# A change to a kernel

A Trainium2 kernel in raw Bass. Each change is traced through the code before it is run; then its result is given, and at the end why.

## The inputs

From the reference program:

~~~python
kernel_name = 'mk_decoder_preln_d2_seqx_r8_05be36'
~~~

The reference program's inputs, by name, type and shape:

~~~text
x: float32 [16, 64, 256]
ctx_1024: float32 [16, 64, 128]
mask_BxS2_bf1: bool [16, 64]
L0_attn_W_in: float32 [1280, 256]
L0_attn_W_dt: float32 [512, 128]
L0_attn_b_dt: float32 [512]
L0_attn_conv_w: float32 [512, 1, 4]
L0_attn_conv_b: float32 [512]
L0_attn_A_log: float32 [512, 16]
L0_attn_D_param: float32 [512]
L0_attn_W_out: float32 [256, 512]
L0_xattn_Wq: float32 [256, 2048]
L0_xattn_Wk: float32 [128, 2048]
L0_xattn_Wv: float32 [128, 2048]
L0_xattn_Wo: float32 [2048, 256]
L0_xattn_gq: float32 [128]
L0_xattn_gk: float32 [128]
L0_ffn_w_router: float32 [2, 256]
L0_ffn_w_fc: float32 [2, 1024, 256]
L0_ffn_w_proj: float32 [2, 256, 1024]
L1_attn_Wqkv: float32 [768, 256]
L1_attn_b_qkv: float32 [768]
L1_attn_Wout: float32 [256, 256]
L1_attn_b_out: float32 [256]
L1_xattn_Wq: float32 [256, 2048]
L1_xattn_Wk: float32 [128, 1024]
L1_xattn_Wv: float32 [128, 1024]
L1_xattn_Wo: float32 [2048, 256]
L1_ffn_w_gate: float32 [1024, 256]
L1_ffn_w_up: float32 [1024, 256]
L1_ffn_w_down: float32 [256, 1024]
~~~

## The kernel

This version passes the check below. Parts that the changes do not touch are left out, as marked.

~~~python
from contextlib import ExitStack
import concourse.bass as bass
from concourse import mybir
F32 = mybir.dt.float32
BF16 = mybir.dt.bfloat16
U8 = mybir.dt.uint8
ALU = mybir.AluOpType
ACT = mybir.ActivationFunctionType
AX = mybir.AxisListType
B, S, D = 16, 64, 256
TOK = B * S
NT = TOK // 128
KH = D // 128
HALF = TOK // 2
# ... lines 15 to 17 left out
CD, HD, NH = 128, 128, 16
# ... lines 19 to 31 left out
        self.sem, self.n = sem, 0
# ... lines 33 to 36 left out
def work_turns(order):
    seen, turns = {"act": 0, "dve": 0}, {}
    for w, (job, by) in enumerate(order):
        seen[by] += 1
        turns[job] = (w, by, seen[by])
    return turns
def program(nc, io, out):
    ctx = ExitStack()
    with ctx:
        def sb(name, shape, dt=F32):
            return ctx.enter_context(nc.sbuf_tensor(name, shape, dt))
        sems = {}
        def sem(name):
            if name not in sems:
                sems[name] = ctx.enter_context(nc.semaphore(name))
            return sems[name]
# ... lines 53 to 55 left out
        x = sb("x", [128, NT, D])
        xn = sb("xn", [128, NT, D])
        xnT = sb("xnT", [128, KH, TOK])
        ctxT = sb("ctxT", [128, TOK])
        ctxn = sb("ctxn", [128, NT, CD])
        stats = sb("stats", [128, NT, 6])
        mv = sb("mv", [128, NT, 2])
        rstd = sb("rstd", [128, NT])
# ... lines 64 to 69 left out
        ps = ctx.enter_context(nc.psum_tensor("ps", [128, 8, 512], F32))
        region = {"A": sb("region_a", [128, 48 * 256]), "B": sb("region_b", [128, 48 * 256]),
# ... lines 72 to 74 left out
        def view(name, kb, shape, dt=F32, rows=128):
            size = 4 if dt == F32 else 2 if dt == BF16 else 1
            n = 1
            for d in shape:
                n *= d
            a = int(kb * 256)
            words = n * size // 4
            v = region[name][0:rows, a:a + words]
            if dt != F32:
                v = v.bitcast(dt)
            if len(shape) == 2:
                v = v.rearrange("p (a b) -> p a b", b=shape[1])
            if len(shape) == 3:
                v = v.rearrange("p (a b c) -> p a b c", b=shape[1], c=shape[2])
            return v
# ... lines 90 to 101 left out
        m_rest, m_dtl, m_e, m_ln, m_pos, m_acc = [view("A", 4 * i, [TOK]) for i in range(6)]
        m_below, m_sq, m_poly = m_rest, view("B", 40, [TOK]), view("B", 44, [TOK])
        m_wconv = view("B", 12, [NK, 128])
        m_xs = view("D", 0, [B, S])
        m_da = [view(r, kb, [B, S]) for r, kb in (("C", 0), ("C", 4), ("A", 24))]
# ... lines 107 to 109 left out
        m_delta = [view("C", 48 + 4 * i, [B, S]) for i in range(2)]
        m_du = view("C", 56, [TOK])
        m_braw = view("A", 28, [TOK])
        m_bb = [xn[:, 4 * i:4 * i + 4, :].rearrange("p t n -> p (t n)") for i in range(2)]
        m_zs = view("C", 60, [TOK])
        wq = view("A", 0, [KH, NH * HD])
        wk = view("A", 16, [NH * HD])
        wvT = view("A", 24, [NH, CD])
        wo = view("A", 32, [NH, D])
        wqT1 = view("A", 0, [NH, D])
        wkT1 = view("A", 16, [NKV, CD])
        wvT1 = view("A", 20, [NKV, CD])
        wo1 = view("A", 24, [NH, D])
        wvo = view("C", 0, [NH, D])
        k_sq = view("C", 16, [4, HALF])
        q_sq = view("C", 24, [4, HALF])
        k_T = view("C", 32, [4, HALF])
        k_rn = [view("D", 0, [4, S * 4]), view("B", 32, [4, S * 4])]
        q_rows = view("B", 41, [HALF])
        wqk = view("C", 16, [NH, KH, CD])
        mask_add = view("C", 32, [B // 2, S])
        mask_f = view("C", 36, [B // 2, S])
        q_T = view("C", 40, [4, HALF])
        sm_t = view("C", 48, [B, S])
# ... lines 134 to 139 stand in the diff
        f_neg = [view("C", 32 + 2 * i, [HALF]) for i in range(2)]
        f_leaky = [view("C", 36 + 2 * i, [HALF]) for i in range(2)]
        f_act = [view("C", 40 + 2 * i, [HALF]) for i in range(4)]
        f_router = view("B", 40, [KH, 2])
        a_wqkv = view("B", 32, [KH, 3 * D])
        a_wout = view("B", 38, [KH, D])
        a_bias = view("A", 40, [NH, S])
        a_bv = view("A", 44, [D])
        a_bo = view("A", 45, [D])
        a_qh = [view("C", 8 * i, [KH, TOK]) for i in range(2)]
        a_k = view("C", 16, [KH, TOK])
        a_v = view("C", 24, [NT, D])
        a_t = [view("C", 32 + 4 * i, [4, 4, S]) for i in range(2)]
        a_e = [view("C", 40 + 4 * i, [4, 4, S]) for i in range(2)]
        a_pT = [view("C", 48 + 4 * i, [4, 2, 128]) for i in range(2)]
        a_top = view("C", 56, [4, 4])
        a_den = view("C", 57, [NT, NH])
        a_o = view("B", 24, [NT, D])
        a_oT = view("D", 0, [KH, HALF])
        def a_heads(i):
            return slice(4 * (i % 4), 4 * (i % 4) + 4)
        def ln_bank(ln, g):
            return tiles2(2 + g % 2 if ln == 3 else g)
# ... lines 163 to 167 left out
        t_xr = view("A", 0, [NT, D])
        t_xqT = view("A", 8, [KH, TOK], BF16)
        t_h = [view("A", 12 + 4 * i, [HID]) for i in range(2)]
        t_gate = [view("A", 20 + 4 * i, [HID]) for i in range(2)]
        t_r = [view("A", 28 + 4 * i, [HID]) for i in range(2)]
        t_hqT = [view("A", 36 + 2 * i, [HB, 128], BF16) for i in range(2)]
        t_xsc, t_xrs, t_hsc, t_hrs, t_gsc, t_usc, t_dsc = [small[:, 8 * i:8 * i + 8] for i in (3, 4, 6, 7, 8, 9, 10)]
        magic_col, unmagic_col = small[:, 40:41], small[:, 41:42]
        def tiles2(a):
            return ps[:, a, :].rearrange("p (t n) -> p t n", t=2)
        def xt_bank(g):
            return tiles2(g if g < 2 else 4 + g)
        def pair(a):
            return ps[:, a:a + 2, :].rearrange("p a n -> p (a n)")
# ... lines 182 to 187 left out
        def inputs(u):
            return pair(2 * (u % 2))
# ... lines 190 to 199 left out
        def paired(layer, it):
            return int(layer == 0 and it < 7)
        def head_order(layer):
            order = []
            if layer == 1:
                order += [(("wvo", i, 0), "act") for i in range(NH // 2)]
                order += [(("wqk", i, 0), "act") for i in range(NH // 2)]
            for it in range(8 + 1):
                if it < 8:
                    for a in range(4):
                        order += [(("q", it, a), "act")]
                        if layer == 0:
# ... lines 212 to 214 left out
                    if layer == 0:
                        order += [(("ss", it, 0), "act"), (("ss", it, 1), "act"), (("qr", it, 0), "act")]
                if it >= 1:
                    order += [(("pT", it - 1, c), "dve") for c in range(2)]
                if it < 8 and layer == 0:
                    order += [(("qn", it, 0), "act")]
                if it >= 1:
                    order += [(("o", it - 1, n), "act") for n in range(2 * paired(layer, it - 1), 4)]
            return order
        TURNS = [work_turns(head_order(0)), work_turns(head_order(1))]
        block = ctx.enter_context(nc.Block())
        @block.sync
        def _(sp):
# ... lines 228 to 246 left out
            load(ctxn[:, :, :], io["ctxn"], "ld_x0")
# ... lines 248 to 257 left out
            for u in range(NK * DST):
# ... lines 259 to 273 left out
                if k == NK - 1 and n >= 2 and n < DST - 2:
# ... lines 275 to 277 left out
                    piece = slice(HALF * (n % 4), HALF * (n % 4) + HALF)
# ... lines 279 to 285 left out
            sp.wait_ge(sem("ln_xn"), 2 * NT)
            for name, dst in (("f_router", f_router), ("f_fc", f_fc), ("f_proj", f_proj)):
                load(dst, io[name], "ld_f")
            sp.wait_ge(sem("ln_xn"), 3 * NT)
# ... lines 290 to 302 left out
            for t in range(NT):
                sp.wait_ge(sem("y_done"), t + 1)
                sp.dma_start(out[:, t, :], x[:, t, :]).then_inc(sem("st_out"), 16)
            sp.wait_ge(sem("st_out"), 16 * NT)
        @block.gpsimd
        def _(pool):
# ... lines 309 to 321 left out
            def gate(k):
                pool.wait_ge(sem("m_yd"), k + 1)
                pool.wait_ge(sem("m_zs"), k + 1)
                pool.tensor_tensor(m_u[:, k, :], m_u[:, k, :], m_zs, ALU.mult).then_inc(sem("m_yg"), 1)
            for u in range(NK * DST - 1):
# ... lines 327 to 337 left out
                if n == 4 and k >= 1:
                    gate(k - 1)
# ... lines 340 to 347 left out
            pool.wait_ge(sem("ln_xn"), 4 * NT)
            pool.tensor_tensor(x[:, :, :], x[:, :, :], a_bo.unsqueeze(1).to_broadcast([128, NT, D]), ALU.add)\
# ... lines 350 to 353 left out
            for i in range(3):
                for c in range(4):
                    w = t_w[i][:, HALF * c:HALF * c + HALF]
# ... lines 357 to 360 left out
                    pool.tensor_scalar(t_wq[i][:, HALF * c:HALF * c + HALF], w, MAGIC, None, ALU.subtract)\
                        .then_inc(sem("t_wq"), 1)
        @block.scalar
        def _(act):
# ... lines 365 to 388 left out
            def done(what, k):
                act.wait_ge(sem("m_proj"), proj_no(what, k))
                return pair(proj_pair(what, k))
# ... lines 392 to 419 left out
            def lags(q, parts=range(DCONV)):
                src = done("x", q).rearrange("p (b t) -> p b t", t=S)
                if q:
                    act.wait_ge(sem("m_conv"), 1)
                for lag in parts:
                    rows = slice(32 * lag, 32 * lag + 32)
                    last = act.activation(m_xs[rows, :, lag:], src[rows, :, :S - lag], ACT.Copy)
# ... lines 427 to 434 left out
            act.activation(m_dtl, pair(0), ACT.Copy).then_inc(sem("m_dtl"), 1)
            act.wait_ge(sem("m_proj"), 2)
            part0(pair(2), 64)
# ... lines 438 to 440 left out
            act.activation(m_braw[0:64], pair(2)[0:64], ACT.Copy).then_inc(sem("m_braw"), 1)
# ... lines 442 to 446 left out
            for u in range(NK * DST):
# ... lines 448 to 452 left out
                act.activation(m_da[u % 3][:, :, 1:S], m_delta[k % 2][:, :, 1:S], ACT.Exp,
# ... lines 454 to 485 left out
            def cross(layer, beside):
                turns, tag = TURNS[layer], f"x{layer}"
                filled, freed = sem(tag + "_filled"), sem(tag + "_free_act")
                def bank(job):
                    w = turns[job][0]
                    act.wait_ge(filled, w + 1)
                    return ps[:, 6 + w % 2, :]
                def folded(i):
                    b = bank(("wvo", i, 0))
                    act.activation(wvo[:, 2 * i:2 * i + 2, :].rearrange("p a n -> p (a n)"), b,
                                   ACT.Copy).then_inc(freed, 1)
                if layer == 1:
                    for i in range(NH // 2):
                        folded(i)
                        beside(-1, f"fold {i}")
                    for i in range(NH // 2):
                        b = bank(("wqk", i, 0))
                        act.activation(wqk[:, 2 * i:2 * i + 2].rearrange("p a b c -> p (a b c)"), b,
                                       ACT.Copy).then_inc(freed, 1)
                        beside(-1, f"wqk {i}")
# ... lines 506 to 508 left out
                def queries(it, a):
                    b = bank(("q", it, a))
                    if layer == 0:
# ... lines 512 to 515 left out
                def keys(it, a):
                    b = bank(("k", it, a))
                    act.activation(k_sq[:, a, :], b, ACT.Square)
                    act.activation(k_T[:, a, :], b, ACT.Copy).then_inc(freed, 1)
                def key_norms(it):
                    for c in range(2):
                        b = bank(("ss", it, c))
# ... lines 523 to 526 left out
                        act.wait_ge(freed, turns[("ss", it, c)][2])
                        act.activation(rn, rn, ACT.Exp, scale=-0.5).then_inc(sem("x0_rk"), 1)
                    act.activation(q_rows, bank(("qr", it, 0)), ACT.Copy).then_inc(freed, 1)
                def query_norms(it):
                    b = bank(("qn", it, 0))
                    lnq = small[:, 96:112]
                    act.activation(lnq, b[:, 0:16], ACT.Ln, scale=1.0 / HD, bias=eps_col).then_inc(freed, 1)
                    act.wait_ge(freed, turns[("qn", it, 0)][2])
                    if it >= 1:
                        act.wait_ge(sem("x0_raw"), it)
                    act.activation(small[:, 112:128], lnq, ACT.Exp, scale=-0.5).then_inc(sem("x0_rq"), 1)
                def contexts(it):
                    if paired(layer, it):
                        act.wait_ge(sem(tag + "_c"), it + 1)
# ... lines 541 to 547 stand in the diff
                    for a in range(4):
                        if it < 8:
                            queries(it, a)
                        if it >= 1 and a == 1:
                            exps(it - 1)
                        if it < 8 and layer == 0:
                            keys(it, a)
                            if it < 2:
                                folded(4 * it + a)
                        beside(it, f"head {a}")
                    if it < 8 and layer == 0:
                        key_norms(it)
                        query_norms(it)
                    beside(it, "contexts")
                    if it >= 1:
                        contexts(it - 1)
                    beside(it, "end")
# ... lines 565 to 614 left out
            def projected(n):
                c, half, is_k = n // 4, n // 2 % 2, n % 2
                act.wait_ge(sem("a_proj"), n + 1)
                src, cs = ps[:, 4 + n if n < 4 else 6 + n % 2, :], slice(c * HALF, c * HALF + HALF)
# ... lines 619 to 632 left out
            def a_turned(i):
                if i >= 2:
                    act.wait_ge(sem("a_ctx"), i - 1)
                for c in range(2):
                    act.wait_ge(sem("a_tr"), 2 * i + c + 1)
                    act.activation(a_pT[i % 2][:, 2 * c:2 * c + 2].rearrange("p a b c -> p (a b c)"), ps[:, 6 + c, :],
                                   ACT.Copy).then_inc(sem("a_pT"), 1)
            def a_rows_turned(half):
                for g in range(2):
                    act.wait_ge(sem("a_otr"), 2 * half + g + 1)
                    act.activation(a_oT[:, :, 256 * g:256 * g + 256], tiles2(2 * half + g), ACT.Copy)\
# ... lines 644 to 675 left out
            def last_rstd(g):
                act.wait_ge(sem("ln_var"), 4 * 5 + g + 1)
                r = rstd[:, 2 * g:2 * g + 2]
                after(act.activation(r, mv[:, 2 * g:2 * g + 2, 1], ACT.Ln, bias=eps_col))
                act.activation(r, r, ACT.Exp, scale=-0.5).then_inc(sem("ln_rstd"), 1)
            def rounded_rows(g):
                act.wait_ge(sem("t_xs"), g + 1)
                for t in (2 * g, 2 * g + 1):
                    last = act.activation(t_xr[:, t, :], xn[:, t, :], ACT.Identity, scale=t_xrs[:, t:t + 1],
                                          bias=magic_col)
                last.then_inc(sem("t_xr"), 1)
            def turned_rows(g):
                act.wait_ge(sem("t_xtr"), g + 1)
                act.activation(t_xqT[:, :, 256 * g:256 * g + 256], xt_bank(g), ACT.Identity, bias=unmagic_col)\
                    .then_inc(sem("t_xT"), 1)
            def gated(s):
                act.wait_ge(sem("t_g"), s + 1)
                act.wait_ge(sem("t_sc"), s // 2 + 1)
                if s >= 2:
                    act.wait_ge(sem("t_prod"), s - 1)
                act.activation(t_gate[s % 2], pair(0), ACT.Silu, scale=t_gsc[:, s:s + 1]).then_inc(sem("t_gate"), 1)
            def rounded(t):
                act.wait_ge(sem("t_hr"), t + 1)
                if t >= 2:
                    act.wait_ge(sem("t_htr"), t - 1)
                act.activation(t_r[t % 2], t_h[t % 2], ACT.Identity, scale=t_hrs[:, t:t + 1],
                               bias=magic_col).then_inc(sem("t_round"), 1)
            def turned_products(t):
                act.wait_ge(sem("t_htr"), t + 1)
                if t >= 2:
                    act.wait_ge(sem("t_dn"), t - 1)
                act.activation(t_hqT[t % 2].rearrange("p k n -> p (k n)"), pair(2), ACT.Identity,
                               bias=unmagic_col).then_inc(sem("t_hT"), 1)
            def beside_x1(it, at):
# ... lines 710 to 717 left out
                if (it, at) == (5, "end"):
                    last_rstd(0)
                    last_rstd(1)
                if (it, at) == (6, "head 3"):
                    rounded_rows(0)
                    rounded_rows(1)
                if (it, at) == (7, "head 3"):
                    turned_rows(0)
                    turned_rows(1)
                if (it, at) == (8, "head 3"):
                    gated(0)
                if (it, at) == (8, "contexts"):
                    gated(1)
            cross(1, beside_x1)
            gated(2)
            rounded(0)
            gated(3)
# ... lines 735 to 752 stand in the diff
                    rounded(s - 1)
                turned_products(s - 2)
        @block.tensor
        def _(pe):
            def ln_turn(ln, g):
                pe.wait_ge(sem("ln_xn"), 8 * ln + 2 * g + 2)
                for k in range(KH):
                    for a in range(2):
                        last = pe.transpose(ln_bank(ln, g)[:, k, 128 * a:128 * a + 128],
                                            xn[:, 2 * g + a, 128 * k:128 * k + 128], ident[:, :])
# ... lines 763 to 770 left out
            def project(pair_at, lhs, rows=128, rhs=None, halves=KH, cs=(0, 1)):
                for c in cs:
                    for k in range(halves):
                        last = pe.matmul(ps[0:rows, pair_at + c, :], lhs(k),
                                         (rhs if rhs is not None else xnT[:, k, :])[:, c * HALF:c * HALF + HALF],
# ... lines 776 to 795 left out
            def put_b(u):
# ... lines 797 to 803 left out
                for c in range(2):
                    last = pe.matmul(ps[:, 2 * (u % 2) + c, :], sel_b[:, u % 32, :],
                                     m_sb[:, u // 32, c * HALF:c * HALF + HALF], start=True, stop=True)
                last.then_inc(sem("m_b"), 1)
            def add_state(u):
# ... lines 809 to 814 left out
                for c in range(2):
                    last = pe.matmul(ps[:, 4 + c, :], ident[:, :], m_hc[u % 3][:, c * HALF:c * HALF + HALF],
                                     start=(n == 0), stop=(n == DST - 1))
                last.then_inc(sem("m_y"), 1)
            def out_rows(t, k):
                at = tiles2(6 + t // 2 if t < 4 else t // 2)[:, t % 2, :]
# ... lines 821 to 860 left out
            for c in range(2):
                pe.wait_ge(sem("m_hc_last"), c + 1)
                pe.matmul(ps[:, 4 + c, :], ident[:, :], m_hc[(NK * DST - 1) % 3][:, c * HALF:c * HALF + HALF],
# ... lines 864 to 878 left out
            def cross(layer, beside):
                turns, tag = TURNS[layer], f"x{layer}"
                by_turn = {w: (by, n) for w, by, n in turns.values()}
                pe.wait_ge(sem("ld_" + tag), 64)
                def bank(job):
                    w = turns[job][0]
                    if w >= 2:
                        by, n = by_turn[w - 2]
                        pe.wait_ge(sem(f"{tag}_free_{by}"), n)
                    return ps[:, 6 + w % 2, :]
                filled = sem(tag + "_filled")
                wv_h, wo_h = (wvT, wo) if layer == 0 else (wvT1, wo1)
                def fold(i):
                    b = bank(("wvo", i, 0))
                    for a in range(2):
                        h = 2 * i + a
                        last = pe.matmul(b[:, 256 * a:256 * a + 256], wv_h[:, h if layer == 0 else h // 2, :],
                                         wo_h[:, h, :], start=True, stop=True)
                    last.then_inc(filled, 1)
                if layer == 1:
                    pe.wait_ge(sem("a_pT"), 16)
                    for i in range(NH // 2):
                        fold(i)
                        beside(-1, f"fold {i}")
                    for i in range(NH // 2):
                        b = bank(("wqk", i, 0))
# ... lines 905 to 909 left out
                        last.then_inc(filled, 1)
                def cols(it):
                    return slice(it // 4 * HALF, it // 4 * HALF + HALF)
                def queries(it, a):
                    h = 4 * (it % 4) + a
                    b = bank(("q", it, a))
                    for k in range(KH):
                        w = wq[:, k, HD * h:HD * h + HD] if layer == 0 else wqk[:, h, k, :]
                        last = pe.matmul(b, w, xnT[:, k, cols(it)], start=(k == 0), stop=(k == KH - 1))
                    last.then_inc(filled, 1)
                def keys(it, a):
                    h = 4 * (it % 4) + a
                    pe.matmul(bank(("k", it, a)), wk[:, HD * h:HD * h + HD], ctxT[:, cols(it)],
                              start=True, stop=True).then_inc(filled, 1)
                def key_squares(it):
                    for c in range(2):
                        b = bank(("ss", it, c))
                        pe.wait_ge(sem("x0_free_act"), turns[("k", it, 2 * c + 1)][2])
                        for a in range(2):
                            for r in range(2):
                                sq = k_sq[:, 2 * c + a, :].rearrange("p (j r k) -> p r j k", r=2, k=S)[:, r]
                                last = pe.matmul(b[64 * r:64 * r + 64, 256 * a:256 * a + 256], ones[:, 0:64], sq,
                                                 start=True, stop=True)
                        last.then_inc(filled, 1)
                def query_squares(it):
                    b = bank(("qr", it, 0))
                    for a in range(4):
                        last = pe.matmul(b[32 * a:32 * a + 32, :], ones[:, 0:32], q_sq[:, a, :], start=True, stop=True)
                    last.then_inc(filled, 1)
                def query_norms(it):
                    b = bank(("qn", it, 0))
                    pe.wait_ge(sem("x0_free_act"), turns[("qr", it, 0)][2])
# ... lines 942 to 944 left out
                    last.then_inc(filled, 1)
                def scores(it):
                    pe.wait_ge(sem(tag + "_free_act"), turns[("q", it, 3)][2])
                    if it >= 1:
                        pe.wait_ge(sem("x0_raw" if layer == 0 else "x1_t"), it)
                    elif layer == 1:
                        pe.wait_ge(sem("t_ws"), 1)
                    if it >= 1 and paired(layer, it - 1):
                        pe.wait_ge(sem(tag + "_c_free"), 2 * it)
                    if layer == 0:
                        pe.wait_ge(sem("x0_free_act"), turns[("k", it, 3)][2])
                    for a in range(4):
                        keys_T = k_T[:, a, :] if layer == 0 else ctxT[:, cols(it)]
                        for b in range(B // 2):
                            c = 256 * (a % 2) + S * (b // 2)
                            last = pe.matmul(ps[64 * (b % 2):64 * (b % 2) + 64, 4 + a // 2, c:c + S],
                                             q_T[:, a, S * b:S * b + S], keys_T[:, S * b:S * b + S],
                                             start=True, stop=True)
                    last.then_inc(sem(tag + "_s"), 1)
                def turn_probs(it):
                    pe.wait_ge(sem(tag + "_p"), it + 1)
                    for c in range(2):
                        b = bank(("pT", it, c))
                        for m in range(4):
                            at = 8 * c + 2 * m
# ... lines 970 to 999 stand in the diff
                        last.then_inc(sem(tag + "_out"), 1)
                for it in range(8 + 2):
                    beside(it, "begin")
                    for a in range(4):
                        if it < 8:
                            queries(it, a)
                            if layer == 0:
# ... lines 1007 to 1013 stand in the diff
                        key_squares(it)
                        query_squares(it)
                    beside(it, "turn")
                    if 1 <= it <= 8:
                        turn_probs(it - 1)
                    if it < 8 and layer == 0:
                        query_norms(it)
# ... lines 1021 to 1028 stand in the diff
                if half:
                    pe.wait_ge(sem("f_x"), 1)
                else:
                    pe.wait_ge(sem("ld_f"), 48)
                pe.wait_ge(sem("ln_T"), 4 * 2 + 2 * half + 2)
                for t in range(4):
                    for k in range(KH):
                        at = HALF * half + 128 * t
                        last = pe.matmul(ps[:, 0, 2 * t:2 * t + 2], xnT[:, k, at:at + 128], f_router[:, k, :],
                                         start=(k == 0), stop=(k == KH - 1))
                last.then_inc(sem("f_logit"), 1)
            def hidden(n):
                c, e, hb = n // (2 * HB), n // HB % 2, n % HB
                if n < 2:
                    pe.wait_ge(sem("x0_raw"), 8)
# ... lines 1044 to 1050 left out
                for k in range(KH):
                    last = pe.matmul(ps[:, 4 + n % 4, :], f_fc[:, k, HID * e + 128 * hb:HID * e + 128 * hb + 128],
                                     xnT[:, k, c * HALF:c * HALF + HALF], start=(k == 0), stop=(k == KH - 1))
                last.then_inc(sem("f_h"), 1)
            def expert_out(n):
# ... lines 1056 to 1065 left out
                for t in range(4):
                    last = pe.matmul(tiles2(2 * e + t // 2)[:, t % 2, :], f_act[n % 4][:, 128 * t:128 * t + 128],
# ... lines 1068 to 1070 left out
            def beside_x0(it, at):
# ... lines 1072 to 1083 left out
                if (it, at) == (8, "context"):
# ... lines 1085 to 1092 left out
            def a_project(n):
# ... lines 1094 to 1101 left out
                for k in range(KH):
                    last = pe.matmul(ps[:, 4 + n if n < 4 else 6 + n % 2, :], a_wqkv[:, k, col:col + 128],
                                     xnT[:, k, HALF * c:HALF * c + HALF], start=(k == 0), stop=(k == KH - 1))
                last.then_inc(sem("a_proj"), 1)
            def a_values(half):
                for j in (2 * half, 2 * half + 1):
                    for s in range(2):
                        for r in range(2):
                            b = 4 * j + 2 * r + s
                            for k in range(KH):
                                last = pe.matmul(tiles2(j)[64 * r:64 * r + 64, s, :], xnT[:, k, S * b:S * b + S],
                                                 a_wqkv[:, k, 2 * D:3 * D], start=(k == 0), stop=(k == KH - 1))
                    last.then_inc(sem("a_vproj"), 1)
            def a_scores(i):
# ... lines 1116 to 1122 left out
                for j in range(4):
                    for s in range(2):
                        b = 8 * half + 2 * j + s
                        for e in range(2):
                            for a in range(2):
                                rows, c = slice(64 * (g % 2) + 32 * a, 64 * (g % 2) + 32 * a + 32), 256 * e + S * j
                                last = pe.matmul(ps[64 * s:64 * s + 64, 4 + a, c:c + S],
                                                 a_qh[e][rows, g // 2, S * b:S * b + S],
                                                 a_k[rows, g // 2, S * b:S * b + S], start=True, stop=True)
                last.then_inc(sem("a_s"), 1)
            def a_turn(i):
# ... lines 1134 to 1136 left out
                for c in range(2):
                    for a in range(2):
                        for j in range(2):
                            at = 256 * a + 128 * j
                            last = pe.transpose(ps[:, 6 + c, at:at + 128],
# ... lines 1142 to 1144 left out
            def a_context(i):
# ... lines 1146 to 1148 left out
                for a in range(4):
                    c = HDS * (h0 + a)
                    for j in range(2):
                        for s in range(2):
                            for r in range(2):
                                last = pe.matmul(ps[64 * s:64 * s + 64, 2 * half + r, 256 * j + c:256 * j + c + HDS],
# ... lines 1155 to 1158 left out
            def a_turn_rows(half):
                pe.wait_ge(sem("a_o"), 2 * half + 2)
                for g in (2 * half, 2 * half + 1):
                    for k in range(KH):
                        for a in range(2):
                            last = pe.transpose(tiles2(g)[:, k, 128 * a:128 * a + 128],
                                                a_o[:, 2 * g + a, 128 * k:128 * k + 128], ident[:, :])
                    last.then_inc(sem("a_otr"), 1)
            def a_out(half):
                for g in (2 * half, 2 * half + 1):
                    pe.wait_ge(sem("a_oT"), g + 1)
                    for t in range(2):
                        at = 256 * (g % 2) + 128 * t
                        for k in range(KH):
                            last = pe.matmul(tiles2(g)[:, t, :], a_oT[:, k, at:at + 128], a_wout[:, k, :],
# ... lines 1174 to 1243 left out
            def widen(t, w, at, name):
                for c in range(2):
                    for k in range(KH):
                        last = pe.matmul(ps[:, at + c, :], t_xqT[:, k, 128 * t:128 * t + 128],
                                         w[:, k, 512 * c:512 * c + 512], start=(k == 0), stop=(k == KH - 1))
                last.then_inc(sem(name), 1)
            def gate(s):
                if s == 0:
                    pe.wait_ge(sem("t_wq"), 8)
                    pe.wait_ge(sem("t_xT"), 2)
                else:
                    pe.wait_ge(sem("t_xT"), s // 2 + 1)
                    pe.wait_ge(sem("t_gate"), s)
                widen(s, t_gate_q, 0, "t_g")
            def up(s):
                if s == 0:
                    pe.wait_ge(sem("x1_t"), 8)
                else:
                    pe.wait_ge(sem("t_prod"), s)
                widen(s, t_up_q, 4, "t_u")
            def turn_products(t):
                pe.wait_ge(sem("t_clip"), t + 1)
                if t >= 1:
                    pe.wait_ge(sem("t_hT"), t)
                else:
                    pe.wait_ge(sem("ln_var"), 4 * 5 + 4)
                for k in range(HB):
                    last = pe.transpose(ps[:, 2 + k // 4, 128 * (k % 4):128 * (k % 4) + 128],
                                        t_r[t % 2][:, 128 * k:128 * k + 128], ident[:, :])
                last.then_inc(sem("t_htr"), 1)
            def down(t):
                pe.wait_ge(sem("t_hT"), t + 1)
                if t == 0:
                    pe.wait_ge(sem("t_wq"), 12)
                if t < 2:
                    pe.wait_ge(sem("t_xT"), 3 + t)
                else:
                    pe.wait_ge(sem("y_done"), t - 1)
                for k in range(HB):
                    last = pe.matmul(ps[:, 6 + t % 2, 0:D], t_hqT[t % 2][:, k, :], t_down_q[:, k, :],
                                     start=(k == 0), stop=(k == HB - 1))
                last.then_inc(sem("t_dn"), 1)
            def beside_x1(it, at):
# ... lines 1287 to 1292 left out
                if (it, at) == (0, "head 1"):
                    ln_turn(4, 2)
                    ln_turn(4, 3)
                if (it, at) == (4, "begin"):
                    pe.wait_ge(sem("ln_T"), 4 * 4 + 4)
                if (it, at) == (7, "head 1"):
                    turn_rows(0)
                    turn_rows(1)
                if (it, at) == (8, "begin"):
                    gate(0)
                if (it, at) == (8, "head 1"):
# ... lines 1304 to 1311 stand in the diff
                    up(2)
            pe.wait_ge(sem("t_abs"), 3)
            pe.wait_ge(sem("a_t"), 8)
            pe.matmul(ps[:, 4, 0:3], ones[:, :], small[:, 13:16], start=True, stop=True).then_inc(sem("t_sum"), 1)
            cross(1, beside_x1)
            up(3)
# ... lines 1318 to 1327 stand in the diff
                    gate(s + 1)
                if s <= NT + 1:
                    turn_products(s - 2)
                down(s - 3)
        @block.vector
        def _(dve):
            step = Counted(sem("dve_step"))
            def after(ins):
                step.on(ins)
                dve.wait_ge(step.sem, step.n)
            def ln_add(ln, g, ready=None):
                if ready is not None:
                    dve.wait_ge(ready, g + 1)
                    src = tiles2(6 + g) if ln == 1 and g < 2 else tiles2(g)
                    after(dve.tensor_tensor(x[:, 2 * g:2 * g + 2, :], src, x[:, 2 * g:2 * g + 2, :], ALU.add))
                for t in (2 * g, 2 * g + 1):
                    last = dve.bn_stats(stats[:, t, :], x[:, t, :])
# ... lines 1345 to 1388 left out
            def first_step():
# ... lines 1390 to 1394 left out
                dve.tensor_copy(m_rowsT, pair(proj_pair("C", 0))).then_inc(sem("m_cT"), 1)
# ... lines 1396 to 1405 left out
            def skip(k):
                dve.wait_ge(sem("m_y"), DST * (k + 1))
                dve.scalar_tensor_tensor(out=m_u[:, k, :], in0=m_u[:, k, :], scalar=mpar[:, k, 5:6], in1=pair(4),
                                         op0=ALU.mult, op1=ALU.add).then_inc(sem("m_yd"), 1)
            rest_of(pair(2), 64)
# ... lines 1411 to 1439 left out
            cs = [slice(c * HALF, c * HALF + HALF) for c in range(2)]
# ... lines 1441 to 1447 left out
            for c in range(2):
                dve.wait_ge(sem("m_y_last"), c + 1)
                after(dve.scalar_tensor_tensor(out=m_u[:, k, cs[c]], in0=m_u[:, k, cs[c]], scalar=mpar[:, k, 5:6],
                                               in1=ps[:, 4 + c, :], op0=ALU.mult, op1=ALU.add))
                dve.tensor_tensor(m_u[:, k, cs[c]], m_u[:, k, cs[c]], m_zs[:, cs[c]], ALU.mult)\
                    .then_inc(sem("m_yg_last"), 1)
            def cross(layer, beside):
                turns, tag = TURNS[layer], f"x{layer}"
                filled, freed = sem(tag + "_filled"), sem(tag + "_free_dve")
                def bank(job):
                    w = turns[job][0]
                    dve.wait_ge(filled, w + 1)
                    return ps[:, 6 + w % 2, :]
                top, den = small[:, 128:144], small[:, 144:160]
                def over_keys(col16):
                    return col16.unsqueeze(2).to_broadcast([128, B, S])
                def shift(it):
                    s = pair(4).rearrange("p (a b) -> p a b", b=S)
                    dve.wait_ge(sem(tag + "_s"), it + 1)
                    if layer == 0:
                        dve.wait_ge(sem("x0_rq"), it + 1)
                        dve.tensor_tensor(sm_t, s, over_keys(small[:, 112:128]), ALU.mult)\
                            .then_inc(sem("x0_raw"), 1)
                        dve.wait_ge(sem("x0_raw"), it + 1)
                        dve.wait_ge(sem("x0_rk"), 2 * it + 2)
                        ins = dve.tensor_tensor(sm_t, sm_t, k_rn[it % 2].rearrange("p a (j k) -> p (a j) k", k=S),
                                                ALU.mult)
                    else:
                        by_head = mask_add[:, 4 * (it // 4):4 * (it // 4) + 4, :].unsqueeze(1)
                        ins = dve.scalar_tensor_tensor(out=sm_t.rearrange("p (a j) k -> p a j k", a=4),
                                                       in0=s.rearrange("p (a j) k -> p a j k", a=4), scalar=QSCALE,
                                                       in1=by_head.to_broadcast([128, 4, 4, S]),
# ... lines 1480 to 1484 left out
                def divide(it):
                    dve.wait_ge(sem(tag + "_exp"), it + 1)
                    if layer == 1:
                        by_head = mask_f[:, 4 * (it // 4):4 * (it // 4) + 4, :].unsqueeze(1)
                        e = sm_e.rearrange("p (a j) k -> p a j k", a=4)
                        after(dve.tensor_tensor(e, e, by_head.to_broadcast([128, 4, 4, S]), ALU.mult))
                    after(dve.tensor_reduce(den, sm_e, AX.X, ALU.add))
                    if layer == 1:
# ... lines 1493 to 1495 left out
                for it in range(1, 8 + 1):
                    shift(it - 1)
                    beside(it, "divide")
                    divide(it - 1)
                    beside(it, "turned")
                    for c in range(2):
                        dve.tensor_copy(p_T[:, 2 * c:2 * c + 2, :].rearrange("p a n -> p (a n)"),
                                        bank(("pT", it - 1, c))).then_inc(freed, 1)
                    beside(it, "end")
            lg = ps[:, 0, 0:NT].rearrange("p (t e) -> p t e", e=2)
# ... lines 1506 to 1523 left out
            def leaky(n):
                h = ps[:, 4 + n % 4, :]
# ... lines 1526 to 1530 left out
            def add_expert(done):
                c, e = (done - 1) // 2, (done - 1) % 2
                dve.wait_ge(sem("f_pr"), HB * done)
                for t in range(4):
                    tt = 4 * c + t
                    last = dve.scalar_tensor_tensor(out=x[:, tt, :], in0=tiles2(2 * e + t // 2)[:, t % 2, :],
# ... lines 1537 to 1589 left out
            def a_values(half):
                for j in (2 * half, 2 * half + 1):
                    dve.wait_ge(sem("a_vproj"), j + 1)
                    dve.tensor_tensor(a_v[:, 2 * j:2 * j + 2, :], tiles2(j),
                                      a_bv.unsqueeze(1).to_broadcast([128, 2, D]), ALU.add).then_inc(sem("a_v"), 1)
            def a_shifts(i):
# ... lines 1596 to 1599 left out
                dve.tensor_tensor(t, pair(4).rearrange("p (a b k) -> p a b k", a=4, k=S),
                                  a_bias[:, a_heads(i), :].unsqueeze(2).to_broadcast([128, 4, 4, S]),
# ... lines 1602 to 1604 left out
                dve.tensor_tensor(t, t, a_top.unsqueeze(3).to_broadcast([128, 4, 4, S]),
# ... lines 1606 to 1611 left out
            def a_divide(half):
# ... lines 1613 to 1616 left out
                for r in range(2):
                    for j in range(2):
                        t = 4 * half + 2 * j + r
                        last = dve.tensor_tensor(
                            a_o[:, t, :].rearrange("p (h d) -> p h d", d=HDS),
                            tiles2(2 * half + r)[:, j, :].rearrange("p (h d) -> p h d", d=HDS),
# ... lines 1623 to 1648 left out
            after(dve.tensor_scalar(ws, ps[:, 4, 0:3], 1.0 / (HID * D), EPS, ALU.mult, ALU.add))
# ... lines 1650 to 1662 left out
            def added_rows(g):
                dve.wait_ge(sem("x1_out"), g + 1)
                after(dve.tensor_tensor(x[:, 2 * g:2 * g + 2, :], tiles2(g), x[:, 2 * g:2 * g + 2, :], ALU.add))
                for t in (2 * g, 2 * g + 1):
                    last = dve.bn_stats(stats[:, t, :], x[:, t, :])
                after(last)
                for t in (2 * g, 2 * g + 1):
                    last = dve.bn_aggr(mv[:, t, :], stats[:, t, :])
                last.then_inc(sem("ln_var"), 1)
            def scaled_rows(g):
                c = slice(2 * g, 2 * g + 2)
                dve.wait_ge(sem("ln_rstd"), 4 * 5 + g + 1)
                for t in (2 * g, 2 * g + 1):
                    last = dve.tensor_scalar(xn[:, t, :], x[:, t, :], mv[:, t, 0:1], rstd[:, t:t + 1],
                                             ALU.subtract, ALU.mult)
                after(last)
                after(dve.tensor_reduce(t_xsc[:, c], xn[:, c, :], AX.X, ALU.max, apply_absolute_value=True))
                after(dve.tensor_scalar(t_xsc[:, c], t_xsc[:, c], 1.0 / 127.0, EPS, ALU.mult, ALU.add))
                dve.reciprocal(t_xrs[:, c], t_xsc[:, c]).then_inc(sem("t_xs"), 1)
            def clipped_rows(g):
                c = slice(2 * g, 2 * g + 2)
                dve.tensor_scalar(t_gsc[:, c], t_xsc[:, c], ws[:, 0:1], None, ALU.mult)
                dve.tensor_scalar(t_usc[:, c], t_xsc[:, c], ws[:, 1:2], None, ALU.mult).then_inc(sem("t_sc"), 1)
                dve.wait_ge(sem("t_xr"), g + 1)
                dve.tensor_scalar(t_xr[:, c, :], t_xr[:, c, :], MAGIC + 127.0, MAGIC - 128.0, ALU.min, ALU.max)\
                    .then_inc(sem("t_xc"), 1)
            def product(s):
                h, c = t_h[s % 2], slice(s, s + 1)
                dve.wait_ge(sem("t_sc"), s // 2 + 1)
                dve.wait_ge(sem("t_gate"), s + 1)
                dve.wait_ge(sem("t_u"), s + 1)
                if s >= 2:
                    dve.wait_ge(sem("t_round"), s - 1)
                dve.scalar_tensor_tensor(out=h, in0=pair(4), scalar=t_usc[:, c], in1=t_gate[s % 2],
                                         op0=ALU.mult, op1=ALU.mult).then_inc(sem("t_prod"), 1)
                dve.wait_ge(sem("t_prod"), s + 1)
                after(dve.tensor_reduce(t_hsc[:, c], h, AX.X, ALU.max, apply_absolute_value=True))
                after(dve.tensor_scalar(t_hsc[:, c], t_hsc[:, c], 1.0 / 127.0, EPS, ALU.mult, ALU.add))
                dve.reciprocal(t_hrs[:, c], t_hsc[:, c]).then_inc(sem("t_hr"), 1)
                after(dve.tensor_tensor(t_dsc[:, c], t_hsc[:, c], ws[:, 2:3], ALU.mult))
            def clipped(t):
                dve.wait_ge(sem("t_round"), t + 1)
                dve.tensor_scalar(t_r[t % 2], t_r[t % 2], MAGIC + 127.0, MAGIC - 128.0, ALU.min, ALU.max)\
                    .then_inc(sem("t_clip"), 1)
            def result(t):
                dve.wait_ge(sem("t_dn"), t + 1)
                dve.scalar_tensor_tensor(out=x[:, t, :], in0=ps[:, 6 + t % 2, 0:D], scalar=t_dsc[:, t:t + 1],
                                         in1=x[:, t, :], op0=ALU.mult, op1=ALU.add).then_inc(sem("y_done"), 1)
            def beside_x1(it, at):
                if (it, at) == (5, "end"):
                    added_rows(0)
                    added_rows(1)
                if (it, at) == (6, "divide"):
                    scaled_rows(0)
                    scaled_rows(1)
                if (it, at) == (6, "end"):
                    clipped_rows(0)
                    clipped_rows(1)
# ... lines 1721 to 1746 stand in the diff
        return a.reshape(-1, 128, a.shape[1]).transpose(1, 0, 2)
    def heads(a, n):
        return a.reshape(n, 128, a.shape[1]).transpose(1, 0, 2)
    w = i["L0_attn_W_in"]
    cut = np.cumsum([DI, DXB, DXB, DI])
    z, xb, bm, cm, dt = np.split(w, cut, axis=0)
    def grouped(a):
        return a.reshape((NK, 8, DST) + a.shape[1:]).swapaxes(1, 2).reshape(a.shape)
    cm = grouped(cm)
    z = grouped(z)
    xb = np.broadcast_to(xb.reshape(2, 1, 32, D), (2, DCONV, 32, D)).reshape(2 * 128, D)
# ... lines 1758 to 1770 left out
    ctxn = ctx.reshape(4, 2, 2, S, CD).transpose(1, 3, 0, 2, 4).reshape(128, NT, CD)
    row = np.arange(96)[:, None] % 32
    sel_b = np.repeat((row == np.arange(32)[None, :])[:, :, None], 128, axis=2)
    pos = np.arange(1 - S, 1)
    slope = 0.5 ** (np.arange(1, NH + 1) * (8.0 / NH))
    causal = np.arange(S)[None, None, :] <= (np.arange(128) % S)[:, None, None]
# ... lines 1777 to 1780 left out
    r = {
        "x": i["x"].reshape(NT, 128, D).transpose(1, 0, 2),
        "ctxT": ctx.reshape(TOK, CD).T, "ctxn": ctxn,
# ... lines 1784 to 1806 left out
def kernel(**inputs):
# ... lines 1808 to 1815 left out
    out = nc.dram_tensor("out_x", (128, NT, D), F32, kind="ExternalOutput").ap()
    program(nc, io, out)
    got = run_bass_kernel_spmd(nc, [arrays], core_ids=[0]).results[0]["out_x"]
    return np.ascontiguousarray(np.asarray(got).transpose(1, 0, 2)).reshape(B, S, D)
~~~

## The check

Each version is built for the chip and then run in the instruction-level simulator with its race detector on. The run must end, and the outputs must be finite and agree with the reference within bounds. A version can fail by a data race, a semaphore race, a deadlock, NaN or inf, wrong values, a read of memory that it has not written, or a refusal by the build. The simulator fills memory that was never written with NaN and refuses most reads of bytes that still belong to an earlier tile.

## Change 1, to the kernel above

~~~diff
--- before.py
+++ after.py
@@ -134,6 +134,7 @@
         sm_e = view("C", 52, [B, S])
         mask_u8 = view("C", 60, [B, S], U8)
         o_T = view("C", 56, [4, HALF])
+        o_Ts = [[o_T, o_T], [o_T, view("A", 40, [4, HALF])]]
         p_T = view("B", 44, [4, 256])
         f_fc = view("B", 0, [KH, 2 * HID])
         f_proj = view("B", 16, [2 * HB, D])
@@ -541,7 +542,7 @@
                     for n in range(4):
                         own = paired(layer, it) and n < 2
                         b = ps[:, 4 + n, :] if own else bank(("o", it, n))
-                        act.activation(o_T.rearrange("p a (t s n) -> p t s a n", s=2, n=S)[:, n],
+                        act.activation(o_Ts[layer][it % 2].rearrange("p a (t s n) -> p t s a n", s=2, n=S)[:, n],
                                        b.rearrange("p (s a n) -> p s a n", s=2, a=4), ACT.Copy)\
                             .then_inc(sem(tag + "_c_free") if own else freed, 1)
                 for it in range(8 + 1):
@@ -735,18 +736,21 @@
             exp_tables()
             last_rstd(2)
             rounded(1)
+            rounded_rows(2)
+            last_rstd(3)
             turned_products(0)
-            last_rstd(3)
-            rounded_rows(2)
             rounded(2)
+            turned_rows(2)
+            gated(4)
             turned_products(1)
             rounded_rows(3)
-            turned_rows(2)
-            gated(4)
             rounded(3)
             turned_products(2)
+            gated(5)
             turned_rows(3)
-            for s in range(5, NT + 2):
+            rounded(4)
+            turned_products(3)
+            for s in range(6, NT + 2):
                 if s < NT:
                     gated(s)
                 if s <= NT:
@@ -970,30 +974,28 @@
                             last = pe.transpose(b[:, 128 * m:128 * m + 128],
                                                 sm_t[:, at:at + 2, :].rearrange("p a b -> p (a b)"), ident[:, :])
                         last.then_inc(filled, 1)
-                def context(it):
-                    pe.wait_ge(sem(tag + "_free_dve"), turns[("pT", it, 1)][2])
-                    if paired(layer, it):
-                        pe.wait_ge(sem("x0_raw"), it + 1)
-                    def half_batch(b, r, m, s):
-                        mov = p_T[64 * r:64 * r + 64, :, 128 * m + S * s:128 * m + S * s + S]
-                        return pe.matmul(b.rearrange("p (s a q) -> p s a q", s=2, a=4)[:, s],
-                                         ctxn[64 * r:64 * r + 64, 4 * (it // 4) + 2 * m + s, :], mov,
-                                         start=True, stop=True)
-                    for m in range(2):
-                        own = paired(layer, it) and m == 0
-                        banks = [ps[:, 4 + r, :] if own else bank(("o", it, 2 * m + r)) for r in range(2)]
-                        for s in range(2):
-                            for r in range(2):
-                                last = half_batch(banks[r], r, m, s)
-                                if s and not own:
-                                    last.then_inc(filled, 1)
-                        if own:
-                            last.then_inc(sem(tag + "_c"), 1)
+                def context(it, m):
+                    if m == 0:
+                        pe.wait_ge(sem(tag + "_free_dve"), turns[("pT", it, 1)][2])
+                        if paired(layer, it):
+                            pe.wait_ge(sem("x0_raw"), it + 1)
+                    own = paired(layer, it) and m == 0
+                    banks = [ps[:, 4 + r, :] if own else bank(("o", it, 2 * m + r)) for r in range(2)]
+                    for s in range(2):
+                        for r in range(2):
+                            mov = p_T[64 * r:64 * r + 64, :, 128 * m + S * s:128 * m + S * s + S]
+                            last = pe.matmul(banks[r].rearrange("p (s a q) -> p s a q", s=2, a=4)[:, s],
+                                             ctxn[64 * r:64 * r + 64, 4 * (it // 4) + 2 * m + s, :], mov,
+                                             start=True, stop=True)
+                            if s and not own:
+                                last.then_inc(filled, 1)
+                    if own:
+                        last.then_inc(sem(tag + "_c"), 1)
                 def project_out(it, t):
                     if t == 0:
                         pe.wait_ge(sem(tag + "_free_act"), turns[("o", it, 3)][2])
                     for a in range(4):
-                        last = pe.matmul(tiles2(2 * (it // 4) + t // 2)[:, t % 2, :], o_T[:, a, 128 * t:128 * t + 128],
+                        last = pe.matmul(tiles2(2 * (it // 4) + t // 2)[:, t % 2, :], o_Ts[layer][it % 2][:, a, 128 * t:128 * t + 128],
                                          wvo[:, 4 * (it % 4) + a, :], start=(it % 4 == 0 and a == 0 and t % 2 == 0),
                                          stop=(it % 4 == 3 and a == 3), skip_group_check=True)
                     if t % 2 and it % 4 == 3:
@@ -1007,7 +1009,7 @@
                                 keys(it, a)
                                 if it < 2:
                                     fold(4 * it + a)
-                        if it >= 2:
+                        if it >= 2 and (layer == 0 or it >= 8 or a < 2):
                             project_out(it - 2, a)
                         beside(it, f"head {a}")
                     if it < 8 and layer == 0:
@@ -1021,8 +1023,13 @@
                     if it < 8 and layer == 1:
                         scores(it)
                     beside(it, "context")
-                    if 1 <= it <= 8:
-                        context(it - 1)
+                    for m in range(2):
+                        if 1 <= it <= 8:
+                            context(it - 1, m)
+                        if layer == 1 and 2 <= it < 8:
+                            project_out(it - 2, 2 + m)
+                        if m == 0:
+                            beside(it, "pair")
                     if it < 8 and layer == 0:
                         scores(it)
             def route(half):
@@ -1304,8 +1311,9 @@
                     up(0)
                 if (it, at) == (8, "context"):
                     gate(1)
+                if (it, at) == (8, "pair"):
+                    up(1)
                 if (it, at) == (9, "begin"):
-                    up(1)
                     gate(2)
                 if (it, at) == (9, "head 1"):
                     gate(3)
@@ -1318,10 +1326,14 @@
             turn_products(0)
             turn_rows(2)
             turn_products(1)
+            gate(4)
+            up(4)
             down(0)
-            gate(4)
+            gate(5)
+            turn_products(2)
+            down(1)
             turn_rows(3)
-            for s in range(4, NT + 3):
+            for s in range(5, NT + 3):
                 if s < NT:
                     up(s)
                 if s + 1 < NT:
@@ -1721,26 +1733,27 @@
             cross(1, beside_x1)
             product(0)
             product(1)
+            added_rows(2)
             clipped(0)
-            added_rows(2)
             product(2)
+            scaled_rows(2)
+            added_rows(3)
             clipped(1)
-            added_rows(3)
-            scaled_rows(2)
+            clipped_rows(2)
             product(3)
-            clipped_rows(2)
             scaled_rows(3)
             clipped(2)
+            product(4)
             clipped_rows(3)
-            for s in range(4, NT + 3):
+            clipped(3)
+            result(0)
+            result(1)
+            for s in range(5, NT + 3):
                 if s < NT:
                     product(s)
                 if s <= NT:
                     clipped(s - 1)
-                if s == 4:
-                    result(0)
-                if s >= 4:
-                    result(s - 3)
+                result(s - 3)
 def layouts(i):
     import numpy as np
     def kparts(a):
~~~

### Trace

1. Hunks in order.
   - Views: `o_Ts` is added; layer 1's odd buffer is `view("A", 40, [4, HALF])`, 2048 words, A 40 to 48 KiB.
   - ACT `contexts`: writes `o_Ts[layer][it % 2]`.
   - ACT tail: reorders `rounded_rows`, `last_rstd`, `turned_rows`, `gated`, `rounded`, `turned_products`; its loop now starts at 6.
   - PE `context(it, m)`: split per m (banks 4 to 7; `filled`, `_c`). `project_out` reads `o_Ts`.
   - PE loop: layer 1's `project_out(it-2, 2)` and `(it-2, 3)` move between and after the context halves for it 2 to 7, with a new "pair" hook.
   - PE `beside_x1`: `up(1)` moves from (9, "begin") to (8, "pair").
   - PE tail: `gate(4)`, `up(4)`, `down(0)`, `gate(5)`, `turn_products(2)`, `down(1)`, `turn_rows(3)`, then a loop from 5.
   - DVE tail: reordered, with `product(4)`, `clipped(3)`, `result(0)`, `result(1)` hoisted and the loop from 5.

2. Does the new A view fit, and whose bytes are these? Region A has 48 * 256 words, so 40 + 8 = 48 KiB fits exactly. `wo` (32 to 48), `a_bias` (40 to 44), `a_bv` (44) and `a_bo` (45) lie there. The first write is ACT `contexts(1)` in layer 1. It waits on `filled` from `context(1, ...)`, which waits on DVE's p_T copies, issued after `a_shifts` and `a_values` in DVE's program. Pool's read of `a_bo` updates x ahead of the attention output; its increment is on a line left out. `t_hqT` ends at A 40 and `wo1` ends at 40. The views on lines 163 to 167 are left out, so nothing is claimed about them. No conflict is visible.

3. Can `contexts(it-1)` overwrite a buffer still being read? For it=4, ACT writes `o_Ts[1][1]` for iteration 3. Its previous reader is `project_out(1, 0..3)`, issued by PE in it=3: t=0,1 in the head loop, t=2,3 with the context halves. ACT waits on `filled` from `context(3, ...)`, a later PE matmul. The Trainium skill's TensorE page states that matmuls complete in program order, so that count covers the read. At it=8 `project_out(6, 0..3)` reads buffer 0 while iteration 7 writes buffer 1, last read in it=7. At it=9 `project_out(7, ...)` reads buffer 1 after its t=0 wait on `("o", 7, 3)`. These accesses are ordered.

4. Does the bank sequence still match `head_order`? For layer 1, per iteration, that list has q0..q3, then pT 0,1, then o 0..3. PE now calls `bank(("o", it, 0))` and 1 in m=0, 2 and 3 in m=1, with only fixed-bank work between. The sequence is unchanged. In layer 0, `own` still covers m=0 and the `_c` increment still follows the last matmul. `x1_out` reaches 2 after `project_out(3, 3)` at it=5; DVE's (5, "end") comes after its copies for iteration 4, which are what `context(4, ...)` needs, so no cycle forms there.

5. Does `up(1)` at (8, "pair") close a cycle? It waits for `t_prod` 1 from `product(0)`, which needs `t_gate` 1 (ACT at (8, "head 3")), `t_u` 1 (`up(0)` at (8, "head 1")) and `t_sc` 1. DVE first finishes the p_T copies for 7, filled by `turn_probs(7)` earlier in the same PE iteration. All of these precede the hook, so it passes.

6. Tail, first trips.
   - PE (9): `gate(2)` needs `t_gate` 2; `gate(3)` needs `t_gate` 3 from `gated(2)`; `up(2)` needs `t_prod` 2.
   - DVE: `product(0)`, `product(1)`, `added_rows(2)` (`x1_out` 3), `clipped(0)` after `rounded(0)`, `product(2)`.
   - PE `up(3)` needs `t_prod` 3 and is released.
   - ACT: `gated(3)`, `last_rstd(2)` (`ln_var` 23), `rounded(1)`, then `rounded_rows(2)` waiting for `t_xs` 3 from DVE `scaled_rows(2)`, which needs `ln_rstd` 23, just given. `last_rstd(3)` needs `ln_var` 24 from `added_rows(3)`, next on DVE.
   - DVE goes on through `clipped(1)`, `clipped_rows(2)` (`t_sc` 3), `product(3)` and `scaled_rows(3)`.

7. Tail, middle. PE `turn_products(0)` needs `t_clip` 1 and `ln_var` 24: met. ACT `turned_products(0)` gives `t_hT` 1, and `rounded(2)` gives `t_round` 3. PE `turn_rows(2)` (body left out) feeds ACT `turned_rows(2)`, which waits for `t_xtr` 3 and raises `t_xT` to 3. `turn_products(1)` has `t_clip` 2 and `t_hT` 1. `gate(4)` needs `t_xT` 3 and `t_gate` 4: met. `up(4)` needs `t_prod` 4: met. `down(0)` needs `t_hT` 1, `t_wq` 12 and `t_xT` 3 + 0 = 3: met. `gate(5)` needs `t_xT` 3 and `t_gate` 5 from `gated(4)`: met. `turn_products(2)` needs `t_clip` 3 and `t_hT` 2: met by `clipped(2)` and `turned_products(1)`.

8. PE `down(1)`: can its waits be met? `pe.wait_ge(sem("t_hT"), t + 1)` asks 2: met. Then `if t < 2: pe.wait_ge(sem("t_xT"), 3 + t)` asks `t_xT` 4. The printed increment is in ACT `turned_rows(g)`, one per call; g = 0, 1, 2 have run, so the count is 3. The fourth is `turned_rows(3)`, which first does `act.wait_ge(sem("t_xtr"), g + 1)`, asking `t_xtr` 4.

9. Who raises `t_xtr` to 4? `turn_rows(3)` on PE, which the new order puts directly after `down(1)`. Its body is left out, but the handshake fixes one count per group: `turned_rows(g)` asks g + 1 and reads `xt_bank(g)`, bank 7 for g=3, which only `turn_rows(3)` can fill. In the old order `turn_rows(3)` stood before the loop whose first trip, s=4, called `down(1)`, so the wait could be met. Now PE sits in `down(1)` on a count that depends on its own next call. The wait itself is sensible: `down(1)` writes bank 7, which must be drained of the rows of group 3 first.

10. Could another engine break the wait? ACT proceeds through `rounded_rows(3)`, `rounded(3)`, `turned_products(2)` and `gated(5)`, then stops in `turned_rows(3)`. DVE proceeds through `product(4)`, `clipped_rows(3)`, `clipped(3)` and `result(0)`, then stops in `result(1)` on `t_dn` 2, which `down(1)` should give. SP waits for `y_done` 2. No engine left running raises `t_xT` or `t_xtr`.

11. Remaining loops: ACT 6 to 9, PE 5 to 10 and DVE 5 to 10 would cover every index once, but are not reached. The double buffer and the hook closed. The certain fault, on every schedule, is the cycle `down(1)` → `t_xT` 4 → `turned_rows(3)` → `t_xtr` 4 → `turn_rows(3)` behind `down(1)`. The forecast is a hang.

Verdict before the run: it deadlocks (chance of passing: 3 in 100).

### Result

The version deadlocked.

~~~text
DeadlockException: Deadlock detected!
simulate(): machine quiescent with 39 timeline(s) still parked — deadlock:
  core 0 I-1933: parked on SemWait { wait: SyncWait { sync_type: semaphore, id: 207, ant_name: Some("t_xtr"), wait_mode: sem_ge_imm, wait_value: Some(4), wait_reg: None }, receive_overhead_ns: 8 }
  core 0 I-281: parked on SemWait { wait: SyncWait { sync_type: semaphore, id: 136, ant_name: Some("y_done"), wait_mode: sem_ge_imm, wait_value: Some(2), wait_reg: None }, receive_overhead_ns: 0 }
  core 0 I-5423: parked on SemWait { wait: SyncWait { sync_type: semaphore, id: 208, ant_name: Some("t_xT"), wait_mode: sem_ge_imm, wait_value: Some(4), wait_reg: None }, receive_overhead_ns: 29 }
~~~

## Trying a fix

Steps 8 and 9 found it: I-5423, parked on `t_xT` 4, fits `down(1)`; I-1933, parked on `t_xtr` 4, fits `turned_rows(3)`; I-281 on `y_done` 2 is SP downstream. The repair must issue `turn_rows(3)` before `down(1)`.

~~~diff
--- before.py
+++ after.py
@@ -1332,6 +1332,6 @@
             gate(5)
             turn_products(2)
+            turn_rows(3)
             down(1)
-            turn_rows(3)
             for s in range(5, NT + 3):
                 if s < NT:
~~~

`turn_rows(3)` likely needs only `clipped_rows(3)`, which rests on `rounded_rows(3)` and `product(4)`; both have their inputs by then. ACT reaches `turned_rows(3)` after `turn_products(2)`, `down(0)` and `gate(5)`, all still earlier on PE. The later loops then balance: `down(2)` asks `t_hT` 3 and `y_done` 1. The remaining risk is a race the hang hid, chiefly at A 40 to 48 KiB, where left-out views may lie. Chance of passing: 82 in 100.

The patched version passed the check.

The run confirms that the swap cures the fault: `turn_rows(3)` now precedes `down(1)`, and the wait on `t_xT` stays. It adds no order that the waits did not already demand, since `down(1)` waits for those rows anyway. The forecast guessed at the left-out body of `turn_rows`; the pass fits that guess but does not show the body. The feared race at A 40 to 48 KiB was not reported; the patched version was not run on a chip.

## Why change 1 failed

The rule comes from the code's own waits and order: a count that an engine waits for must not depend, directly or through other engines, on a call later in its own queue. The kernel before the change called `turn_rows(3)` ahead of its loop. By the Trainium skill's architecture overview, engines have their own instruction streams and synchronise only through semaphores, so a chip would hang as well (not run).

The trace in hindsight. The forecast of a hang was right. Steps 8 and 9 decided it, and both hold in their account of the cycle.

Step 9 has one false phrase: "bank 7 for g=3, which only `turn_rows(3)` can fill". `down` writes `ps[:, 6 + t % 2, 0:D]`, bank 7 for every odd t, and `bank(job)` in `cross` also returns bank 7 for odd turns. What is particular to `turn_rows(3)` is the rows of group 3.

Steps 7 and 9 rested on the left-out body of `turn_rows`; the parked waits and the pass after the swap support that reading. Step 2 left the views on omitted lines open; the patched version, which keeps `o_Ts`, passed in the simulator.

To carry over. When calls in an engine's queue are reordered, take the wait value of each call whose place relative to another has changed, find the increments that make up that count, and check that none of them depends, directly or through other engines, on a call placed later in the same queue.
